# A change to a kernel

A Trainium2 kernel in Tile. Each change is traced through the code before it is run; then its result is given, and at the end why.

## The inputs

From the reference program:

~~~python
kernel_name = 'mk_adj_preln_d4_adj_128_2e8e9f'
~~~

The reference program's inputs, by name, type and shape:

~~~text
x: float32 [128, 128, 128]
adj: int32 [128, 128, 128]
L0_gnn_rel_weights: float32 [8, 128, 128]
L0_gnn_self_w: float32 [128, 128]
L0_gnn_self_b: float32 [128]
L0_gnn_ln_gamma: float32 [128]
L0_gnn_ln_beta: float32 [128]
L1_gnn_W1: float32 [64, 128]
L1_gnn_b1: float32 [64]
L1_gnn_g1: float32 [64]
L1_gnn_be1: float32 [64]
L1_gnn_W2: float32 [1, 64]
L1_gnn_b2: float32 [1]
L1_gnn_Wg: float32 [128, 128]
L1_gnn_bg: float32 [128]
L1_gnn_gg: float32 [128]
L1_gnn_beg: float32 [128]
L1_gnn_Wt: float32 [128, 256]
L1_gnn_bt: float32 [128]
L2_gnn_W: float32 [128, 128]
L2_gnn_b: float32 [128]
L2_gnn_a: float32 [64, 1]
L3_gnn_W: float32 [128, 128]
L3_gnn_a: float32 [256]
~~~

## The kernel

This version passes the check below. Parts that the changes do not touch are left out, as marked.

~~~python
import itertools
from contextlib import ExitStack
import concourse.bass as bass
import concourse.tile as tile
from concourse import mybir
from concourse.masks import make_identity
from concourse._compat import with_exitstack
F32 = mybir.dt.float32
I32 = mybir.dt.int32
BF16 = mybir.dt.bfloat16
U8 = mybir.dt.uint8
AF = mybir.ActivationFunctionType
OP = mybir.AluOpType
AX = mybir.AxisListType
P = 128
G = 4
EPS = 1e-5
BIG = 1.5e38
NEG12 = -9000000000000000.0
NEG_EDGE = -(2.0 ** 53)
KH = 32
KC = 8
ROW = P + 2 * KH
ON_POOL = {1, 3}
SHARED, ITS_K = 2, 7
BY_MAX = 0
FETCHED = 10
NT = KH // KC
KEPT = 5
ONE, TWO = 4, 2
LANDING = 3.0
HOPS, DEEP, ARRIVING, NEAR = 0.1, 0.25, 2.4, 0.025
LATE = {"SP": 0.0, "Pool": 0.02, "ACT": 0.1, "DVE": 0.08, "PE": 0.1}
RANK1 = {"small": 5.5, "on_all": -21, "parts": -20, "ref": 3, "sq": 3, "acc": 4, "both_t": 69.5, "fold": 22.5, "zero": 86.5, "xp": (25, 6.5),
         "xe": (-73.5, 2), "again": (30.5, -38), "pw": (38, -59), "xw": (84, 10.5), "load": 14,
         "mv": 80.5, "deg": -48, "nb": -5, "nbx": -10, "sd": 60, "rs": -7, "sdo": -40, "sdx": -20, "most": -70, "per": 38.5, "hn": 21.5, "hn3": 21.5, "share": -74.5, "pt": 14,
         "hT": -24, "pm": -81.5, "maskT": 22.5, "ph": 19, "hw": 36, "m8": -10.5, "po": -82, "mvo": 36,
         "rso": -75.5, "on": 62, "end": -58.5, "x": -53, "mvx": 54.5, "rsx": -54.5,
         "h1": (-13, -93.5),
         "dp": (0, 4, 8, 12), "d": (48.5, 10, -31.5, -34.5, -16.5, -63, -6, 36, 58.5, -27, -180, -50, -73.5, -31, 64, -37.5),
         "hp": (72.5, -76.5, 26, -8, 34.5, -30, -54, 43.5, 18.5, -53, 1, 6.5, -22, -157, -120, 31),
         "hs": (-114.5, -49, 10.5, -47, 55, -49, -39, -106, -123, 81, -8, -22, -42, -6.5, 17, -105),
         "st": (-5, 6.5, -4, -3.5, -137.5, -143, 69, -12.5, 117, -194.5, -100, 126, -35, -10.5, -62.5, 20.5),
         "abs": (-29.5, 55.5, -114, 8, 2, 59.5, -12.5, 6, -22, 21.5, 3.5, -62.5),
         "out0": (-10.5, -14, -143.5, 23.5), "out": (-10.5, 126, -63.5, 12.5)}
TAKEN = (("pt", "hT"), ("pm", "maskT"), ("ph", "hw"), ("po", "end"))
LANDED = {"load": 6.0, "out": 5.0, "out0": 5.0}
TINY = 2.0 ** -100
BUFS = {"y": 6, "x": 12, "off": 10, "st": 8, "mv2": 3, "rs2": 3, "nb2": 3, "h": 7, "hT2": 3, "v2": 3, "wr2": 7,
        "left2": 5, "right2": 5, "e0": 2, "e1": 2, "e2": 2, "e3": 2, "sums2": 3, "o2": 2, "mv3": 2, "rs3": 2,
        "nb3": 2, "hT3": 2, "v3": 2, "wr3": 3, "left3": 2, "right3": 2, "e": 2, "sums3": 3, "o3": 3, "ex": 3}
TILES = (("y", "lz", "po"), ("x", "lx", "out"), ("off", "off", "ps0 ps2 ps"), ("mv2", "mv2", "rs2"), ("rs2", "rs2", "h2"),
         ("h", "h2", "pt2"), ("h", "h3", "pt3"), ("hT2", "hT2", "pr2"), ("v2", "v2", "sp2"), ("wr2", "w12", "w0 w1 w2 w3"),
         ("left2", "left2", "ps0 ps2"), ("right2", "right2", "ps0 ps2"), ("e0", "e0", "w0"), ("e1", "e1", "w1"),
         ("e2", "e2", "w2"), ("e3", "e3", "w3"), ("o2", "o1", "x2"), ("mv3", "mv3", "rs3"), ("rs3", "rs3", "h3"),
         ("hT3", "hT3", "pr3"), ("v3", "v3", "sp3"), ("wr3", "w13", "pv"), ("left3", "left3", "ps"),
         ("right3", "right3", "ps"), ("e", "e", "pv"), ("o3", "o", "ex x3"), ("ex", "ex", "x4"))
EVERY = 16.7
RANK3 = {"off": 260, "y": 228, "yl": 425, "po": 78, "x1": -85, "mv2": 311, "rs2": 127, "h2": 106, "pt2": -67,
         "hT2": -32, "pr2": 29, "v2": -191, "w12": 226, "wr2": -506, "sp2": 154, "pe2": -472, "left2": -44,
         "right2": -400, "ps0": -41, "e0": -28, "e0m": -161, "w0": 61, "e1": 118, "e1m": -270, "w1": 25,
         "o1": -270, "ps2": -33, "e2": 78, "e2m": 74, "w2": 73, "e3": -271, "e3m": -457, "w3": -134, "o3": 98,
         "x2": -10, "mv3": -52, "rs3": -133, "h3": 71, "pt3": -106, "hT3": 27, "pr3": 92, "v3": -161, "w13": -36,
         "wr3": 125, "sp3": -261, "pe3": -83, "left3": 4, "right3": -32, "ps": -287, "e": 21, "em": -17,
         "pv": -160, "o": -8, "ex": 360, "x3": 119, "x4": 187, "out": 299, "lz": 146, "lx": -73}
JOIN3 = (20, 2, 0, 0, 1, 2, 28, 29, 0, 13, 49, 23, 67, 94, 51, 151,
         131, 78, 137, 199, 221, 127, 166, 143, 241, 183, 223, 276, 237, 165, 178, 294)
def _bcast(src, n):
    return bass.AP(tensor=src.tensor, offset=src.offset, ap=[[0, P], [1, n]])
def _weave(main, side, steps):
    due = 0.0
    for _ in main:
        due += steps
        while due >= 1:
            due -= 1
            next(side, None)
    for _ in side:
        pass
def _staggered(works, gap):
    flying, turn = [], 0
    while True:
        if turn % gap == 0 or not flying:
            flying += list(itertools.islice(works, 1))
            turn = 0
            if not flying:
                return
        turn += 1
        flying = [w for w in flying if next(w, works) is not works]
def _ranked(steps, limits, held, hop, within=0.0):
    named, place = {q[0]: q for q in steps}, {q[0]: n for n, q in enumerate(steps)}
    free, done, left = dict.fromkeys(LATE, 0.0), {}, {tag: [0.0] * n for tag, n in limits.items()}
    needs, reads, open_ = {}, {}, []
    for tag, at, readers in held:
        if at in named:
            of = needs.setdefault(at, {})
            of[tag] = of.get(tag, 0) + 1
            for r in readers:
                reads.setdefault(r, []).append(len(open_))
            open_.append([tag, len(readers), 0.0])
    ready, missing, since, followers = {e: [] for e in free}, {}, {}, {}
    for name, engine, cost, after, rank, begin, work in steps:
        after = [a for a in after if a in named]
        missing[name], since[name] = len(after), begin
        for a in after:
            followers.setdefault(a, []).append(name)
        if not after:
            ready[engine].append(name)
    plan = []
    while len(plan) < len(steps):
        best = None
        for engine, names in ready.items():
            could = []
            for name in names:
                start = max(free[engine], since[name])
                for tag, n in needs.get(name, {}).items():
                    start = max(start, sorted(left[tag])[n - 1] if len(left[tag]) >= n else 1e9)
                could.append((start, named[name][4], place[name], name))
            if could and (best is None or min(could)[0] < best[0]):
                first = min(could)[0]
                best = (first,) + min((c for c in could if c[0] <= first + within), key=lambda c: c[1:3])
        _, start, _, _, name = best
# ... lines 122 to 126 left out
        free[engine], done[name] = round(start + cost - LATE[engine], 2), round(start + cost, 2)
        if engine == "SP":
            done[name] += LANDED.get(name[0], LANDING if isinstance(name[0], str) else ARRIVING)
        elif name[0] == "hp":
            done[name] = round(done[name] + DEEP, 2)
# ... lines 132 to 144 left out
def tile_gnn_stack(ctx: ExitStack, tc: tile.TileContext, a: dict, out: bass.AP):
# ... lines 146 to 148 left out
    const = ctx.enter_context(tc.tile_pool(name="const", bufs=1))
    res = ctx.enter_context(tc.tile_pool(name="res", bufs=1))
    small = ctx.enter_context(tc.tile_pool(name="small", bufs=4))
# ... lines 152 to 169 left out
    def load(name, shape, src, pool=const):
# ... lines 171 to 181 left out
    HP = [dr.tile([P, NT, KC * P], F32, tag=f"hp{b}", name=f"hp{b}") for b in range(NB)]
    slots = [dr.tile([G, P, ROW], F32, tag=f"rows{n}", name=f"rows{n}") for n in range(2)]
# ... lines 184 to 191 left out
    def norm_stats(src, mv, rs):
        st = small.tile([P, G, 6], F32, name="lnst")
        for k in range(G):
            nc.vector.bn_stats(st[:, k, :], src[:, k, :])
        for k in range(G):
            nc.vector.bn_aggr(mv[:, k, :], st[:, k, :])
        rsqrt(rs, mv[:, :, 1])
    def norm(dst, src, mv, rs):
        for k in range(G):
            nc.vector.tensor_scalar(dst[:, k, :], src[:, k, :], mv[:, k, 0:1], rs[:, k:k + 1],
                                    op0=OP.subtract, op1=OP.mult)
    def pre_norm(pool, src, mv=None, rs=None, tag="hn", bufs=2):
        if mv is None:
            mv = small.tile([P, G, 2], F32, name="lnmv")
            rs = small.tile([P, G], F32, name="lnrs")
            norm_stats(src, mv, rs)
        h = pool.tile([P, G, P], F32, tag=tag, bufs=bufs, name="hn")
        norm(h, src, mv, rs)
        nc.vector.tensor_scalar(h, h, 0.0, None, op0=OP.max)
        return h
    def transpose(dst, src, func=AF.Copy):
        pt = sm("pt", "pt" if "pt" in banks else "sm")
        for k in range(G):
            nc.tensor.transpose(pt[:, k, :], src[:, k, :], ident)
        nc.scalar.activation(dst, pt, func)
    def over_group(t):
        return t[:, None, :].to_broadcast([P, G, P])
    def two_stages(general):
# ... lines 220 to 226 left out
        ahead_by = FETCHED - 2 * general
        with tc.tile_pool(name="c0", bufs=1) as c0, tc.tile_pool(name="p0", bufs=2) as p0:
            both = c0.tile([P, 2, P], F32, name="both")
            selfb = fixed([P, G, P], F32, name="selfb")
            XP = [psum.tile([P, 4, P], F32, tag=f"xp{n}", name=f"xp{n}") for n in range(2)]
            gamma, beta = c0.tile([P, P], F32, name="gamma"), XP[1][:, 2, :]
            H1 = {}
            steps = []
            taken = [("sm", (a, g), [(b, g)]) for g in range(NG) for a, b in TAKEN] + [("sm", "on_all", ["selfb"])] * general
            def step(name, engine, cost, after, rank, work):
                of, n = (name, 0) if isinstance(name, str) else name[:2]
                if of in RANK1:
                    per = 16 if of in ("d", "dp", "abs", "hp", "hs", "st") else 4 if of in ("out", "out0") else \
                        2 if of in ("xp", "xe", "again", "pw", "xw") else 1
                    at = n % per // NT if of == "dp" else n % per - (of == "abs") * (n % per // NT + 1) if per > 1 else name[2] if of == "h1" else 0
                    rank = 16 * (n // per) + (RANK1[of][at] if isinstance(RANK1[of], tuple) else RANK1[of])
                steps.append((name, engine, cost, after, rank, 0.0, work))
            XE, XW, diffs, linear, halves, stats = {}, {}, {}, {}, {}, {}
            def difference(i, ks=slice(0, KC), shared=False):
                b, t = divmod(i, NT)
                xe, k = XE[b // 2], b % 2
                on_pool = t in ON_POOL or shared
                if i not in diffs:
                    diffs[i] = room["d"].tile([P, 2, KC, P], F32, tag=f"d{t % 2}", bufs=2 - general, name="d")
                d = diffs[i][:, :, ks, :]
                k0, nk = ks.start, ks.stop - ks.start
                x = xe[:, k, 0:P] if on_pool else XP[b // 2 % 2][:, k, :]
                ahead = xe[:, k, 1 + KC * t + k0:]
                ahead = bass.AP(tensor=ahead.tensor, offset=ahead.offset,
                                ap=[list(ahead.ap[0]), [KH, 2], [1, nk], [1, P]])
                eng = nc.gpsimd if on_pool else nc.vector
                eng.tensor_tensor(d, ahead, x[:, None, None, :].to_broadcast([P, 2, nk, P]),
                                  OP.max if t == BY_MAX else OP.subtract)
            def products(i):
                d = diffs.pop(i).rearrange("p h k i -> p h (k i)")
                hp = linear[i] = big("hp").rearrange("p a b -> p (a b)")
                by_max = i % NT == BY_MAX
                for c in range(0, KC * P, 512):
                    for hh in range(2):
                        nc.tensor.matmul(hp[64 * hh:64 * hh + 64, c:c + 512], w1T2 if by_max else w1T,
                                         d[:, hh, c:c + 512], start=True, stop=not by_max, skip_group_check=True)
                    for hh in range(2 * by_max):
                        nc.tensor.matmul(hp[64 * hh:64 * hh + 64, c:c + 512], XW[i // NT // 2][:, i // NT % 2, :],
                                         both_t.rearrange("p h k i -> p h (k i)")[:, hh, c:c + 512],
                                         start=False, stop=True, skip_group_check=True)
            def evacuate(i):
                b, t = divmod(i, NT)
                if t % 2 == 0:
                    halves[b, t // 2] = held_z()
                if t == 0 and b % G == 0:
                    stats[b // G] = p0.tile([P, 2 * NT + 1, G, 6], F32, name="st")
                nc.scalar.copy(half_of(b, t), linear.pop(i))
            def half_of(b, t):
                return halves[b, t // 2][:, t % 2 * KC * P:(t % 2 + 1) * KC * P]
            def kept(b, half):
                to = HP[b][:, half * NT // 2:(half + 1) * NT // 2, :]
                nc.sync.dma_start(to.rearrange("p a b -> p (a b)"), halves[b, half])
            def statistics(i):
                b, t = divmod(i, NT)
                last = t == NT - 1
                hs, st = half_of(b, t), stats[b // G][:, :, b % G, :]
                nc.vector.bn_stats(st[:, 2 * t, :], hs[:, 0:512])
                nc.vector.bn_stats(st[:, 2 * t + 1, :], hs[:, 512:1024 - P * last])
                if last:
                    nc.vector.bn_stats(st[:, 2 * NT, :], hs[:, 1024 - P:])
            def of_group(g):
                return stats[g].rearrange("p a g (h f) -> p (a g h) f", h=2)
            def reference_mean():
                nc.gpsimd.tensor_scalar(less1, of_group(0)[:, 0, 1:2], -1.0, None, op0=OP.mult)
            def squared(g):
                nc.scalar.activation(of_group(g)[:, :, 0], of_group(g)[:, :, 1], AF.Square, bias=less1)
            def added_up(g):
                total = ST1.rearrange("p a b f -> p (a b f)")
                nc.gpsimd.tensor_tensor(total, total, stats.pop(g).rearrange("p a g f -> p (a g f)"), OP.add)
            def absolute(i):
                nc.scalar.activation(diffs[i], diffs[i], AF.Abs)
            def pairs(i):
                b, t = divmod(i, NT)
                n, by_max = b // 2, t == BY_MAX
                engine, cost, rank = ("Pool", 4.2, i - 3) if t in ON_POOL else ("DVE", 2.26, i - 2)
                free = [("again", n), ("d", i - 2), ("hp", i - 4 + 2 * general)]
                both_parts = [("d", i), ("dp", i)]
                if t == SHARED:
                    step(("dp", i), "Pool", 0.59, free, rank, lambda: difference(i, slice(ITS_K, KC), True))
                    step(("d", i), engine, 2.01, free, rank, lambda: difference(i, slice(0, ITS_K)))
                else:
                    step(("d", i), engine, cost, free, rank, lambda: difference(i))
                if not by_max:
                    step(("abs", i), "ACT", 1.92, both_parts, i - 1, lambda: absolute(i))
                step(("hp", i), "PE", 3.54 if by_max else 1.82,
                     (both_parts if by_max else [("abs", i)]) + [("hp", i - 1), ("hs", i - 2)] + [("xw", n)] * by_max,
                     i, lambda: products(i))
                step(("hs", i), "ACT", 1.0, [("hp", i), ("hs", i - 1)]
                     + [("st", i - 4 * NT), ("out", b - ahead_by // 2)] * (t % 2 == 0), i + 1, lambda: evacuate(i))
                step(("st", i), "DVE", 1.33 if t == NT - 1 else 1.28, [("hs", i), ("st", i - 1)]
                     + [("acc", b // G - 2)] * (t == 0 and b % G == 0), i + 2, lambda: statistics(i))
                if i == 0:
                    step("ref", "Pool", 0.23, [("st", 0)], 3, reference_mean)
                if t == NT - 1 and b % G == G - 1:
                    step(("sq", b // G), "ACT", 0.35, [("st", i), "ref"], i + 3, lambda: squared(b // G))
                    step(("acc", b // G), "Pool", 0.6, [("sq", b // G)], i + 4, lambda: added_up(b // G))
                if t == 1 and b < NB - G:
                    step(("out0", b), "SP", 0.4, [("hs", i)], i + 1.5, lambda: kept(b, 0))
                if t == NT - 1 and b < NB - G:
                    step(("out", b), "SP", 0.4, [("hs", i)], i + 1.5, lambda: kept(b, 1))
            def features(g, half):
                n = 2 * g + half
                s0 = 2 * NT * n - 5
                tiles = lambda m: [(of, i) for i in range(2 * NT * m, 2 * NT * m + 2 * NT) for of in ("d", "dp")]
                def turned():
                    for k in range(2):
                        nc.tensor.transpose(XP[half][:, k, :], H1[g][:, 2 * half + k, :], ident)
                def copied():
                    XE[n] = p0.tile([P, 2, P + 2 * KH], F32, name="xe", bufs=3)
                    nc.scalar.copy(XE[n][:, :, 0:P], XP[half][:, 0:2, :])
                def weighed():
                    for k in range(2):
                        nc.tensor.matmul(XP[half][:, 3, 64 * k:64 * k + 64], XE[n][:, k, 0:P], w1T, start=True, stop=True)
                def negated():
                    XW[n] = p0.tile([P, 2, 64], F32, name="xw", bufs=3)
                    nc.scalar.activation(XW[n], XP[half][:, 3, :].rearrange("p (k o) -> p k o", k=2), AF.Copy, scale=-1.0)
                step(("xp", n), "PE", 0.45, [("h1", g, half), ("xw", n - 2)] + tiles(n - 2), s0 + 0.5, turned)
                step(("xe", n), "ACT", 0.39, [("xp", n), ("pw", n - 3)] + tiles(n - 3), s0 + 0.6, copied)
                step(("again", n), "Pool", 0.29, [("xe", n)], s0 + 1,
                     lambda: nc.gpsimd.tensor_copy(XE[n][:, :, P:], XE[n][:, :, 0:2 * KH]))
                step(("pw", n), "PE", 0.66, [("xe", n)], s0 + 1.5, weighed)
                step(("xw", n), "ACT", 0.29, [("pw", n)] + [("hp", NT * b) for b in (2 * n - 6, 2 * n - 5)], s0 + 2, negated)
            def chain(g):
                bs = slice(g * G, g * G + G)
                s0 = G * NT * g - 31
                t = {}
                own = lambda *names: [(name, g) for name in names]
                def tile0(name, dtype=F32, **kw):
                    t[name] = room["chain"].tile([P, G, P], dtype, tag=name, name=name, **{"bufs": 2} | kw)
                    return t[name]
                def loaded():
                    nc.sync.dma_start(tile0("x", bufs=4 - general), a["x"][bs].rearrange("b t c -> t b c"))
                    nc.sync.dma_start(tile0("adj", I32, bufs=3 - general), a["adj"][bs].rearrange("b t s -> t b s"))
                def added():
                    nc.sync.dma_start(tile0("agg"), AGG[g])
                def moments(name):
                    st = small.tile([P, G, 6], F32, name="lnst")
                    mv = t["mv"] = MV1[:, g] if name == "MV1" else small.tile([P, G, 2], F32, name="lnmv")
                    src = t["x" if name == "MV1" else name]
                    for k in range(G):
                        nc.vector.bn_stats(st[:, k, :], src[:, k, :])
                    for k in range(G):
                        nc.vector.bn_aggr(mv[:, k, :], st[:, k, :])
                def deviation():
                    t["sd"] = small.tile([P, G], F32, name="lnsd")
                    nc.scalar.activation(t["sd"], t["mv"][:, :, 1], AF.Sqrt, bias=eps_c)
                def roots(last=False):
                    rs = t["rs"] = RS1[:, g] if last else small.tile([P, G], F32, name="lnrs")
                    nc.vector.reciprocal(rs, t["sd"])
                def shift():
                    t["nb"] = small.tile([P, G], F32, name="lnnb")
                    nc.gpsimd.tensor_tensor(t["nb"], t["mv"][:, :, 0], t["rs"], OP.mult)
                    nc.gpsimd.tensor_scalar(t["nb"], t["nb"], -1.0, None, op0=OP.mult)
                def masked():
                    nc.gpsimd.tensor_scalar(tile0("mask"), t["adj"], 1, None, op0=OP.is_equal)
                def degree():
                    t["deg"] = small.tile([P, G], F32, name="deg")
                    nc.vector.tensor_reduce(t["deg"], t["mask"] if general else M8[g], AX.X, OP.add)
                def at_least():
                    nc.gpsimd.tensor_scalar(t["deg"], t["deg"], 1e-6, None, op0=OP.max)
                def centred(ks=range(G - 1)):
                    if 0 in ks:
                        tile0("hn")
                    for k in ks:
                        if k == G - 1:
                            nc.gpsimd.tensor_scalar(t["hn"][:, k, :], t["x"][:, k, :], t["rs"][:, k:k + 1],
                                                    t["nb"][:, k:k + 1], op0=OP.mult, op1=OP.add)
                            continue
                        nc.scalar.activation(t["hn"][:, k, :], t["x"][:, k, :], AF.Relu, bias=t["nb"][:, k:k + 1],
                                             scale=t["rs"][:, k:k + 1])
                def shared():
                    src = t["mask"] if general else M8[g]
                    if not general:
                        tile0("mask")
                    for k in range(G):
                        nc.gpsimd.tensor_scalar(t["mask"][:, k, :], src[:, k, :], t["deg"][:, k:k + 1], None, op0=OP.mult)
                def turned(src):
                    t["pt"] = sm("pt")
                    for k in range(G):
                        nc.tensor.transpose(t["pt"][:, k, :], t[src][:, k, :], ident)
                def copied(name, src, func=AF.Copy):
                    nc.scalar.activation(tile0(name), t[src], func)
                def projected():
                    t["ph"] = sm("ph")
                    for k in range(G):
                        nc.tensor.matmul(t["ph"][:, k, :], t["hT"][:, k, :], both[:, 0, :], start=True, stop=True)
                def gathered():
                    po = t["po"] = sm("po")
                    if not general:
                        nc.tensor.matmul(po, ones3, s_parts[:, None, :].to_broadcast([3, G, P]), start=True,
                                         stop=False, skip_group_check=True)
                    for k in range(G):
                        nc.tensor.matmul(po[:, k, :], t["hT"][:, k, :], both[:, 1, :], start=general, stop=False,
                                         skip_group_check=True)
                        nc.tensor.matmul(po[:, k, :], t["maskT"][:, k, :], t["hw"][:, k, :], start=False, stop=True,
                                         skip_group_check=True)
                def joined():
                    nc.vector.tensor_tensor(t["po"], t["po"], t["agg"], OP.add)
                def scaled():
                    po = t["po"]
                    tile0("o")
                    for k in range(G):
                        nc.vector.scalar_tensor_tensor(t["o"][:, k, :], po[:, k, :], t["mv"][:, k, 0:1], gamma,
                                                       op0=OP.subtract, op1=OP.mult)
                    for k in range(G):
                        nc.vector.scalar_tensor_tensor(po[:, k, :], t["o"][:, k, :], t["rs"][:, k:k + 1], beta,
                                                       op0=OP.mult, op1=OP.add)
                def ended():
                    nc.vector.scalar_tensor_tensor(t["x"], t["po"], 0.0, t["x"], op0=OP.max, op1=OP.add)
                def h1(half):
                    if g not in H1:
                        H1[g] = room["chain"].tile([P, G, P], F32, name="h1", bufs=3)
                    for k in (2 * half, 2 * half + 1):
                        nc.scalar.activation(H1[g][:, k, :], t["x"][:, k, :], AF.Relu, bias=t["nb"][:, k:k + 1],
                                             scale=t["rs"][:, k:k + 1])
                step(("load", g), "SP", 1.0, [("h1", g - 2, 1), ("x", g - 2), ("xp", 2 * g - 5)] * (general or g > 3),
                     s0 - 2, loaded)
                if general:
                    step(("agg", g), "SP", 0.4, own("load"), s0 + 6, added)
                begun = own("load") + ([("rsx", 0)] if g == 1 else [("h1", g - 2, 1)])
                if general:
                    step(("mask", g), "Pool", 1.51, begun, s0 + 1, masked)
                step(("mv", g), "DVE", 1.13, begun, s0 + 3, lambda: moments("x"))
                step(("deg", g), "DVE", 0.67, own("mask" if general else "m8"), s0 + 3.1, degree)
                step(("sd", g), "ACT", 0.32, own("mv"), s0 + 4, deviation)
                step(("rs", g), "DVE", 0.15, own("sd"), s0 + 5, roots)
                step(("nb", g), "Pool", 0.46, own("rs"), s0 + 6, shift)
                step(("most", g), "Pool", 0.25, own("deg"), s0 + 5.1, at_least)
                step(("per", g), "DVE", 0.15, own("most"), s0 + 7, lambda: nc.vector.reciprocal(t["deg"], t["deg"]))
                step(("hn", g), "ACT", 1.24, own("nb"), s0 + 7, centred)
                step(("hn3", g), "Pool", 0.54, own("hn"), s0 + 7, lambda: centred((G - 1,)))
                step(("share", g), "Pool", 1.9, own("per"), s0 + 9, shared)
                step(("pt", g), "PE", 0.65, own("hn3"), s0 + 9, lambda: turned("hn"))
                step(("hT", g), "ACT", 0.6, own("pt"), s0 + 9.5, lambda: copied("hT", "pt", AF.Relu))
                step(("pm", g), "PE", 0.65, own("share", "hT"), s0 + 11, lambda: turned("mask"))
                step(("maskT", g), "ACT", 0.59, own("pm"), s0 + 12, lambda: copied("maskT", "pt"))
                step(("ph", g), "PE", 1.17, own("hT") + ["small"], s0 + 11.1, projected)
                step(("hw", g), "ACT", 0.59, own("ph"), s0 + 13, lambda: copied("hw", "ph"))
                step(("m8", g), "Pool", 0.61, begun, s0 + 11,
                     lambda: nc.gpsimd.tensor_scalar(M8[g], t["adj"], 2, 0, op0=OP.min, op1=OP.max))
                step(("po", g), "PE", 2.6, own("maskT", "hw") + ["parts"], s0 + 14, gathered)
                if general:
                    step(("o", g), "DVE", 0.68, own("po", "agg"), s0 + 15, joined)
                step(("mvo", g), "DVE", 1.13, own("o" if general else "po"), s0 + 15.1, lambda: moments("po"))
                step(("sdo", g), "ACT", 0.32, own("mvo", "rs"), s0 + 16, deviation)
                step(("rso", g), "DVE", 0.15, own("sdo", "hn3"), s0 + 17, roots)
                step(("on", g), "DVE", 1.75, own("rso") + ["on_all"], s0 + 20, scaled)
                step(("end", g), "DVE", 0.68, own("on"), s0 + 21, ended)
                step(("x", g), "SP", 0.4, own("end"), s0 + 21.1, lambda: nc.sync.dma_start(X[g], t["x"]))
                step(("mvx", g), "DVE", 1.13, own("end"), s0 + 21.1, lambda: moments("MV1"))
                step(("sdx", g), "ACT", 0.32, own("mvx", "rso"), s0 + 22, deviation)
                step(("rsx", g), "DVE", 0.15, own("sdx", "on", "m8"), s0 + 23, lambda: roots(True))
                step(("nbx", g), "Pool", 0.46, own("rsx"), s0 + 24, shift)
                for half in range(2):
                    step(("h1", g, half), "ACT", 0.86, own("nbx") + [("xp", 2 * g - 5)] + [("h1", g, 0)] * half,
                         s0 + 25 + half, lambda half=half: h1(half))
            found = {}
            zero = c0.tile([P, ROW], F32, name="zero")
            nc.gpsimd.memset(zero, 0.0)
            w1T = fixed([P, 64], F32, name="w1T")
            def small_loads():
# ... lines 493 to 496 left out
                if not general:
# ... lines 498 to 503 left out
            def on_all():
                if general:
# ... lines 506 to 525 left out
            both_t = c0.tile([P, 2, KC, P], F32, name="both_t")
            def no_scores():
                for r in slots:
                    nc.sync.dma_start(r.rearrange("g i r -> i g r"), zero[:, None, :].to_broadcast([P, G, ROW]))
            def both_tokens():
# ... lines 531 to 535 left out
                nc.vector.tensor_tensor(both_t, ahead, ident[:, None, None, :].to_broadcast([P, 2, KC, P]), OP.add)
            fold = fixed([P, 2, 64], F32, name="fold")
            def folds():
                for hh in range(2):
                    nc.gpsimd.tensor_tensor(fold[:, hh, :], ident[:, 0:64], ident[:, 64:128], OP.add)
            step("small", "ACT", 2.7, [], -199, small_loads)
            step("on_all", "PE", 0.6, ["small", ("pt", 0)], -98, on_all)
            if general:
                step("selfb", "ACT", 0.6, ["on_all"], -98, in_group)
            else:
                nc.gpsimd.memset(ones3, 1.0)
                nc.gpsimd.memset(ST1, 0.0)
                step("parts", "DVE", 1.7, ["small"], -20, in_parts)
            step("both_t", "DVE", 2.6, ["small", ("mv", 0), ("deg", 0)], -12, both_tokens)
            step("fold", "Pool", 0.5, [("again", 0)], 99, folds)
            step("zero", "SP", 1.0, [("load", 3), ("x", 0)], 99, no_scores)
            def relations():
                with tc.tile_pool(name="cr", bufs=1) as cr, tc.tile_pool(name="pr", bufs=1) as pr:
                    relw = load("relw", [P, 6, P], a["rel_w"][2:8].rearrange("r c d -> c r d"), pool=cr)
# ... lines 555 to 557 left out
                    for g in range(NG):
# ... lines 559 to 564 left out
                        hT = pr.tile([P, G, P], F32, name="hT")
                        transpose(hT, pre_norm(pr, x))
# ... lines 567 to 570 left out
                        for k in range(G):
# ... lines 572 to 574 left out
                            for r0 in (0, 3):
                                ph = sm("ph")
                                nc.tensor.matmul(ph[:, 0:3, :], hT[:, k, :], relw[:, r0:r0 + 3, :], start=True, stop=True)
                                hw = pr.tile([P, G, P], F32, name="hw")
                                nc.scalar.copy(hw[:, 0:3, :], ph[:, 0:3, :])
                                pa = sm("pa")
                                for r in range(3):
                                    nc.tensor.matmul(pa[:, r, :], mask[:, r0 + r, :], hw[:, r, :], start=True, stop=True)
                                    nc.tensor.matmul(pa[:, 3, r:r + 1], mask[:, r0 + r, :], ones[:, 0:1], start=True, stop=True)
                                rdeg = small.tile([P, 3], F32, name="rdeg")
# ... lines 585 to 590 left out
            if general:
                nc.gpsimd.memset(ST1, 0.0)
                with tc.manual_schedule():
                    for work in _ranked(steps, {"sm": 2}, taken, HOPS, NEAR):
# ... lines 595 to 598 left out
            if not general:
                room["d"] = ctx.enter_context(tc.tile_pool(name="spare", bufs=1, side="right"))
            ring = early_ring.enter_context(tc.tile_pool(name="ring", bufs=1, side="right"))
            if not general:
# ... lines 603 to 618 left out
            def upper_pool(name):
                upper.close()
                return upper.enter_context(tc.tile_pool(name=name, bufs=1, side="right", reuse_waits="tile"))
# ... lines 622 to 640 left out
            if not general:
# ... lines 642 to 649 left out
            in_upper = [] if general else ["upper"]
            if not general:
                g = NG - 1
                step("upper", "SP", 0.8, [("xp", 2 * g), ("xp", 2 * g + 1), ("h1", g, 0), ("h1", g, 1), ("x", g)], NT * NB, upper_fetches)
                step("spare", "SP", 0.8, ["fetch", ("hp", NT * NB - 1)], NT * NB, spare_fetches)
            step("fetch", "SP", 0.8, [("hs", NT * NB - 2), ("st", NT * NB - 2 * NT), ("out", NB - G - 1)] + in_upper, NT * NB, first_fetches)
            later = []
            def in_const(name, *parts, n=P, shape=None):
                t = fixed(shape or [P, n], F32, name=name)
                later.extend((place(t), src) for place, src in parts)
# ... lines 660 to 682 left out
            for n, (dst, src) in enumerate(later * (not general)):
                step(("const", n), "SP", 1.2, [("out", 8 + 2 * n)], NT * (8 + 2 * n) + 2,
                     lambda dst=dst, src=src: nc.sync.dma_start(dst, src))
            with tc.manual_schedule():
                for work in _ranked(steps, {"sm": 2}, taken, HOPS, NEAR):
                    work()
        with tc.tile_pool(name="bn", bufs=1) as bn:
# ... lines 690 to 700 left out
            def fold_sum(tot):
                pf = sm("pf")
                nc.tensor.matmul(pf[:, 0, 0:1], fold.rearrange("p a b -> p (a b)"), tot, start=True, stop=True)
# ... lines 704 to 732 left out
        with tc.tile_pool(name="c1", bufs=1, reuse_waits="tile") as c1, \
                tc.tile_pool(name="p1", bufs=2, reuse_waits="tile") as p1:
# ... lines 735 to 737 left out
            def lent(turn, name, n):
                if general:
# ... lines 740 to 744 left out
            def refill(b):
                if general:
# ... lines 747 to 808 left out
            def slot(b):
# ... lines 810 to 852 left out
                if b == G + 1 and not general:
                    room["turns"] = upper_pool("turns")
                now(b, "s")
            def chain(turn):
# ... lines 857 to 864 left out
                def turned(name, src):
                    t[name] = sm("pt")
                    for k in range(G):
                        nc.tensor.transpose(t[name][:, k, :], src[:, k, 0:P], ident)
                def copied(name, src):
                    t[name] = lent(turn, name, ("hT", "aT", "yT").index(name))
# ... lines 871 to 875 left out
                def again():
# ... lines 877 to 894 left out
                def less_max():
                    e = t["e"]
                    mx = small.tile([P, G], F32, name="mx")
                    nc.vector.tensor_reduce(mx, e, AX.X, OP.max)
                    nc.vector.tensor_tensor(e, e, mx[:, :, None].to_broadcast([P, G, P]), OP.subtract)
                def summed():
                    t["sums"] = small.tile([P, G], F32, name="sums")
# ... lines 902 to 905 left out
                def joined():
                    nc.vector.tensor_tensor(t["x1"], t["x1"], t["po"], OP.add)
# ... lines 908 to 922 left out
                values = lambda tag="sm": product("po", lambda k: t["hT"][:, k, :], lambda k: wtxT, tag)
# ... lines 924 to 926 left out
                if last < 2:
                    at(s1, "s", to_rows)
                    at(s1, "s", again)
                    at(s1 + 2 - last, "s", from_rows)
                else:
                    at(s1 - 4, "s", again)
                    at(s1 - 1, "s", to_rows)
                    at(s1, "s", from_rows)
                if last == 0:
                    plan = ((0, "e", normed), (0, "p", lambda: turned("pt", t["h"])), (0, "l", folded),
                            (1, "am", lambda: copied("hT", "pt")), (1, "p", lambda: turned("put", t["u"])),
# ... lines 938 to 943 left out
                elif last == 1:
                    plan = ((-3, "k", normed), (-2, "p", lambda: turned("pt", t["h"])), (-2, "k", folded),
                            (-2, "l", lambda: turned("put", t["u"])), (-1, "am", lambda: copied("hT", "pt")),
# ... lines 947 to 950 left out
                else:
                    plan = ((-4, "k", normed), (-3, "p", lambda: turned("pt", t["h"])),
                            (-3, "a", lambda: copied("hT", "pt")), (-3, "k", folded),
# ... lines 954 to 968 left out
            def brief():
                t, end = {}, 3 * G
                searched = end + 9 + 3 * NG
# ... lines 972 to 983 left out
                def transposed():
                    pt = t["pt"] = sm("pwt")
                    for i, wx in enumerate((w2x, w3x)):
                        nc.tensor.transpose(pt[:, i, :], wx[:, 0:P], ident)
                    nc.tensor.matmul(pt[:, 2, 0:8], b_2c[:, 0:1].to_broadcast([P, P]), a2.rearrange("p a b -> p (a b)"),
                                     start=True, stop=True)
                def copied():
                    for i in range(2):
                        nc.scalar.copy(t[f"wt{i}"], t["pt"][:, i, :])
                    nc.scalar.copy(t["add_b"], t["pt"][:, 2, 0:8])
# ... lines 994 to 1012 left out
                def one_row():
                    t["pm"] = sm("pm")
                    nc.tensor.transpose(t["pm"][0:1, 0, :], t["tops"][:, NG:NG + 1], ident)
                def decided():
                    above, bound = (t["tops"][0:1, NG + n:NG + n + 1] for n in (1, 2))
                    nc.vector.tensor_reduce(above, t["pm"][0:1, 0, :], AX.X, OP.max)
# ... lines 1019 to 1039 left out
                at(end, "a", scratch)
                at(end, "p", transposed)
                at(end + 1, "am", copied)
                at(end + 1, "p", products)
                at(end + 2, "l", squares)
                at(end + 3, "p", sums)
                at(end + 4, "l", compared)
                at(end + 1, "l", joined)
                for n in range(3):
                    at(end + 5 + n, "l", lambda n=n: piece(n))
                at(end + 8, "l", owners)
                for g in range(NG):
                    at(end + 9 + 3 * g, "l", lambda g=g: highest(g))
# ... lines 1053 to 1055 left out
            with tc.manual_schedule():
                for turn in range(NG):
                    chain(turn)
                if not general:
# ... lines 1060 to 1077 left out
    def last_stage():
        nonlocal psum, banks
        with tc.tile_pool(name="c2", bufs=1) as c2, tc.tile_pool(name="p2", bufs=5) as p2, \
                tc.tile_pool(name="psum3", bufs=1, space=bass.MemoryType.PSUM) as own:
            psum = own
            banks = {"pe": 3, "pt": 2, "sm": 2, "pv": 1}
            w2_2, w_3 = w2x[:, 0:P], w3x[:, 0:P]
            def spread(w, av, n):
                pt = sm("pwt")
                nc.tensor.transpose(pt[:, 0, :], w, ident)
                wt = c2.tile([P, P], F32, name=f"wt{n}")
                nc.scalar.copy(wt, pt[:, 0, :])
# ... lines 1090 to 1102 left out
            parts = c2.tile([3, 4], F32, name="parts")
            nc.vector.memset(parts, 0.0)
            for n in range(3):
# ... lines 1106 to 1108 left out
                nc.vector.scalar_tensor_tensor(parts, one, ident[0:3, n:n + 1], parts, op0=OP.mult, op1=OP.add)
            b_rows = c2.tile([3, 4, P], BF16, name="b_rows")
            nc.vector.tensor_copy(b_rows, parts[:, :, None].to_broadcast([3, 4, P]))
            three = c2.tile([3, P], BF16, name="three")
            nc.vector.memset(three, 1.0)
            def softmax(pes, sums=None):
                mx = small.tile([P, len(pes), 4], F32, name=f"mx{len(pes)}")
# ... lines 1116 to 1130 left out
            def projected(x, w):
                mv = small.tile([P, G, 2], F32, name="lnmv")
                rs = small.tile([P, G], F32, name="lnrs")
                norm_stats(x, mv, rs)
                yield
                h = p2.tile([P, G, P], F32, name="h")
                norm(h, x, mv, rs)
                yield
                hT = p2.tile([P, G, P], F32, name="hT")
                transpose(hT, h, AF.Relu)
                yield
                pr = sm("pr")
                for k in range(G):
                    nc.tensor.matmul(pr[:, k, :], hT[:, k, :], w, start=True, stop=True)
                yield hT, pr
# ... lines 1146 to 1150 left out
            def group(g):
# ... lines 1152 to 1161 left out
                po = sm("po")
                for k in range(G):
                    nc.tensor.matmul(po[:, k, :], yT[:, k, :], wtyT, start=True, stop=True)
                nc.vector.tensor_tensor(x, x, po, OP.add)
# ... lines 1166 to 1168 left out
                hT, pr = got[0]
# ... lines 1170 to 1175 left out
                for k0 in range(0, G, 2):
                    pes = []
                    for k in (k0, k0 + 1):
                        pe = sm("pe", "pe")
                        nc.tensor.matmul(pe, hT[:, k, :], A_i2, start=True, stop=False, skip_group_check=True)
                        for hd in range(4):
                            nc.tensor.matmul(pe[:, hd, :], A_j2[:, hd, :], hT[:, k, :], start=False,
# ... lines 1183 to 1200 left out
                    sums = small.tile([P, 2, 4, 1], F32, name="sums2")
# ... lines 1202 to 1209 left out
                hT, pr = got[0]
# ... lines 1211 to 1213 left out
                nc.tensor.matmul(pe, A_j3[:, 0, :], hT, start=True, stop=False, skip_group_check=True)
                for k in range(G):
                    nc.tensor.matmul(pe[:, k, :], hT[:, k, :], A_i3[:, 0, :], start=False, stop=False,
# ... lines 1217 to 1219 left out
                sums = small.tile([P, 1, G], F32, name="sums3")
# ... lines 1221 to 1239 left out
    with tc.If(nc.values_load(bounded, min_val=0, max_val=1) > 0) as cmp, \
            tc.tile_pool(name="p3", bufs=1, reuse_waits="tile") as p3, \
            tc.tile_pool(name="ps3", bufs=1, space=bass.MemoryType.PSUM, reuse_waits="tile") as ps3:
# ... lines 1243 to 1249 left out
        def attention(n_th, g, fourth):
# ... lines 1251 to 1269 left out
            def load(name, src):
# ... lines 1271 to 1274 left out
            else:
                step("lz", "SP", 0.4, (), lambda: load("y", Z[g]))
                step("lx", "SP", 0.4, (), lambda: load("x", X[g]))
# ... lines 1278 to 1285 left out
            def rest():
                po = bank("po")
                for k in range(G):
                    nc.tensor.matmul(po[:, k, :], t["y"][:, k, :], wtyT, start=True, stop=True)
            step("po", "PE", 1.10, ("yl",), rest, takes=("po",))
            step("x1", "DVE", 0.68, ("po",) + lx, lambda: nc.vector.tensor_tensor(t["x"], t["x"], t["po"], OP.add),
                 last=("po",))
            def layer(n, heads, wx, first):
                q = lambda name: name + str(n)
                N = P + 2 * heads
                mv, rs, nb = q("mv"), q("rs"), q("nb")
                def moments():
                    st = sb("st", [P, G, 6])
                    sb(mv, [P, G, 2])
                    for k in range(G):
                        nc.vector.bn_stats(st[:, k, :], t["x"][:, k, :])
                    for k in range(G):
                        nc.vector.bn_aggr(t[mv][:, k, :], st[:, k, :])
                def root():
                    rsqrt(sb(rs, [P, G]), t[mv][:, :, 1])
                    nc.gpsimd.tensor_tensor(sb(nb, [P, G]), t[mv][:, :, 0], t[rs], OP.mult)
                    nc.gpsimd.tensor_scalar(t[nb], t[nb], -1.0, None, op0=OP.mult)
                def normed():
                    h = sb("h", [P, G, P])
                    for k in range(G):
                        nc.scalar.activation(h[:, k, :], t["x"][:, k, :], AF.Relu, bias=t[nb][:, k:k + 1],
                                             scale=t[rs][:, k:k + 1])
                def turned():
                    pt = bank(q("pt"))
                    for k in range(G):
                        nc.tensor.transpose(pt[:, k, :], t["h"][:, k, :], ident)
                def projected():
# ... lines 1318 to 1322 left out
                    for k in range(G):
                        nc.tensor.matmul(pr[:, k // 2, k % 2, :], t[q("hT")][:, k, :], wx, start=not first,
# ... lines 1325 to 1370 left out
                step(mv, "DVE", 1.26, ("x1",) if first else ("x2",), moments)
                step(rs, "Pool", 1.85, (mv,), root)
                step(q("h"), "ACT", 1.65, (rs,), normed)
                step(q("pt"), "PE", 0.65, (q("h"),), turned, takes=(q("pt"),))
                step(q("hT"), "ACT", 0.59, (q("pt"),), lambda: nc.scalar.copy(sb(q("hT"), [P, G, P]), t[q("pt")]),
                     last=(q("pt"),))
                step(q("pr"), "PE", 1.50 if first else 1.15, (q("hT"),), projected, takes=("2" + q("pr"),))
# ... lines 1378 to 1456 left out
        with tc.manual_schedule():
# ... lines 1458 to 1462 left out
            for work in _ranked(steps, {"one": ONE, "two": TWO} | BUFS, held, HOPS):
# ... lines 1464 to 1470 left out
        with tc.If(nc.values_load(flag, min_val=0, max_val=1) > 0):
# ... lines 1472 to 1501 left out
~~~

## The check

Each version is built for the chip and then run in the instruction-level simulator with its race detector on. The run must end, and the outputs must be finite and agree with the reference within bounds. A version can fail by a data race, a semaphore race, a deadlock, NaN or inf, wrong values, a read of memory that it has not written, or a refusal by the build. The simulator fills memory that was never written with NaN and refuses most reads of bytes that still belong to an earlier tile. Tile gives a tile its slot at its first write; tiles of one tag take their slots in the order in which the code first writes them, while other ready work may be reordered; a deadlock over slots is found when the kernel is built.

## Change 1, to the kernel above

~~~diff
--- before.py
+++ after.py
@@ -304,7 +304,7 @@
                 b, t = divmod(i, NT)
                 n, by_max = b // 2, t == BY_MAX
                 engine, cost, rank = ("Pool", 4.2, i - 3) if t in ON_POOL else ("DVE", 2.26, i - 2)
-                free = [("again", n), ("d", i - 2), ("hp", i - 4 + 2 * general)]
+                free = [("again", n), ("d", i - 2), ("hp", i - 4 - 2 * (t % 2) * (not general) + 2 * general)]
                 both_parts = [("d", i), ("dp", i)]
                 if t == SHARED:
                     step(("dp", i), "Pool", 0.59, free, rank, lambda: difference(i, slice(ITS_K, KC), True))
~~~

### Trace

1. One hunk, in `pairs(i)`. The wait list `free` of steps `("d", i)` and `("dp", i)` changes. When `general` is false and `t` is odd, the product that must be planned first goes from `("hp", i-4)` to `("hp", i-6)`. Even `t` keeps `i-4`; `general` keeps `i-2`. No shape, index, engine or PSUM bank changes. The buffers concerned are the SBUF tiles of tags `d0` and `d1`.

2. Which slot does `d(i)` take? `room["d"].tile([P, 2, KC, P], F32, tag=f"d{t % 2}", bufs=2 - general)`. With `general` false each tag has 2 slots. Tag `d1` serves i = 1, 3, 5, 7, 9: tiles 1 and 3 fill both slots, tile 5 needs tile 1's slot, tile 7 needs tile 3's. So `d(i)` always takes over from `d(i-4)`.

3. Who reads `d(i-4)` last? `absolute` rewrites it in place, then `products(i-4)` pops it and its matmuls read it. The last accessor is step `("hp", i-4)`. The old entry was exactly that step, and with `general` (one slot) it was `i-2`, again the last reader. The new odd entry, `hp(i-6)`, is the reader of the tile before that one in the tag.

4. Does another edge put `hp(i-4)` before `d(i)`? The remaining entries are `("again", n)` and `("d", i-2)`. `d(i-2)` leads to `d(i-4)` and `hp(i-8)`, never to `hp(i-4)`. `again` for n leads to `xe(n)`, which waits for the `d`/`dp` tiles of n-3 and for `xp(n)` with tiles of n-2, and those are `d`, not `hp`. No path guarantees it.

5. Is the slot modelled elsewhere? `_ranked(steps, {"sm": 2}, taken, HOPS, NEAR)` limits only tag `sm`; `taken` holds `TAKEN` pairs and, with `general` only, `on_all`. Tags `d0`/`d1` are absent, so the planner counts no d slots.

6. What does the order decide? The steps run as `for work in _ranked(...): work()` inside `tc.manual_schedule()`, so plan order is code order. If `d(i)` is planned before `hp(i-4)`, the first write of the third tile of `d1` comes while both slots are held by tiles whose last reads are not yet written. That is a slot cycle, found at the build, if `hp(i-4)` also waits, through its inputs or an engine's fixed order, for Pool work planned behind `d(i)`.

7. Does the plan invert the pair? First trip, with time 0 at `again(0)`: Pool runs `d(1)` 0–4.2, `d(3)` and `dp(2)` to about 9, so `d(5)` starts near 9. `hp(0)` starts near 2.5, takes 3.54, and `hp(1)` starts near 6. No inversion there if ACT and DVE are unloaded.

8. Next, `d(7)` starts near 13.2 to 13.8; `hp(3)` waits for `abs(3)`, which ends near 11. The margin is about 2 us, and any queueing on ACT, PE or DVE uses it up.

9. A middle trip, costs per group of four b. Pool: 16 tiles give 4*(8.4 + 0.59) = 36, plus about 5.4 of chain and `acc`, 41.4. ACT: 4*(3*1.92 + 4) = 39, plus about 7.4, less 0.1 per step, near 42. DVE: 37.8 + 7.1, less 0.08 per step, near 41.5. PE: 36 + about 7, less `LATE`, near 40. All four are level, so queues form: `po` holds PE for 2.6, `on` holds DVE for 1.75, `hn` holds ACT for 1.24. `hp(i-4)` waits also for `hs(i-6)` and `hp(i-5)`, and `hp` of t = 0 takes 3.54. When these fall behind, Pool is now free to start `d(i)` first; it needs only `hp(i-6)`. Ranks break ties only within 0.025.

10. Last trips: chain work thins out and the constraint may not bind. Over all tiles one inversion that closes such a cycle suffices. The exact plan depends on left-out lines 122–126 and 132–144, so it cannot be computed fully.

11. Could it become a race or stale data? `XE` slots still wait for `d`/`dp` of n-3, and tile dependencies order overlapping accesses. Those suspicions close.

12. Weighing: the dropped edge is the only one tying reuse of a `d1` slot to its last reader, the planner does not count those slots, and the engines are evenly loaded. At least one `d(i)` planned ahead of `hp(i-4)` is likely, and the forecast is a slot deadlock when the kernel is built. It would pass if the plan never inverts the pair.

Verdict before the run: it deadlocks (chance of passing: 22 in 100).

### Result

The version deadlocked.

~~~text
DeadlockException: Deadlock detected!
Tile d_2472 (needed by I-2473, InstTensorTensor from kernel.py::258) is waiting for a slot of tag 'd1' of pool 'spare' (bufs=2); all of that tag's slots are held by d_2404, d_2440.
If the tiles on a line above must be live at the same time, raise bufs= for their tag or give some of them another tag.
  line 1498, in kernel: with tile.TileContext(nc) as tc:
~~~

## Why change 1 failed

Another version passed the same check. Against the failing version (the hunks that bear on the fault; one other is left out):

~~~diff
--- before.py
+++ after.py
@@ -304,7 +307,7 @@
                 b, t = divmod(i, NT)
                 n, by_max = b // 2, t == BY_MAX
                 engine, cost, rank = ("Pool", 4.2, i - 3) if t in ON_POOL else ("DVE", 2.26, i - 2)
-                free = [("again", n), ("d", i - 2), ("hp", i - 4 - 2 * (t % 2) * (not general) + 2 * general)]
+                free = [("again", n), ("d", i - 2), ("hp", i - 4 + 2 * general)]
                 both_parts = [("d", i), ("dp", i)]
                 if t == SHARED:
                     step(("dp", i), "Pool", 0.59, free, rank, lambda: difference(i, slice(ITS_K, KC), True))
~~~

The message names pool 'spare', tag 'd1', bufs=2. `room["d"]` is that pool when `general` is false, and `tag=f"d{t % 2}", bufs=2 - general` gives odd tiles two slots. Tile i therefore takes over the slot of tile i-4. The last reader of tile i-4 is step `("hp", i-4)`, whose `products` runs the matmuls over `d`.

The change made odd tiles wait only for `("hp", i-6)`. `_ranked` is called with `{"sm": 2}`, so it counts no d slots, and `free` is the only guard. At some i the planner put `("d", i)` ahead of `("hp", i-4)`.

Under `tc.manual_schedule()` each engine issues its steps in plan order. The `tensor_tensor` that first writes d_2472 (I-2473) then comes while d_2404 and d_2440 hold both slots. They are likely tiles i-4 and i-2; d_2404 cannot be released, likely because its last reader waits, through its inputs or an engine's fixed order, for Pool work planned behind the blocked write. The rule of two slots per tag comes from the code and the message. The step index is not printed.

The repair line `("hp", i - 4 + 2 * general)` puts the reader back before the takeover and cures the cause. The passing kernel had the same edge. One other hunk of the passing version is not printed, so its effect cannot be read here; the edge restored without it is the original kernel, which passed.

On a chip. The build stops while the instructions are being ordered, so no program exists and nothing reaches a chip.

The trace in hindsight. The forecast was right and reached the real cause. Steps 2 to 6 decided it: slot reuse at i-4, last reader `hp(i-4)`, no other path, no d count in `_ranked`, fixed plan order on each engine. The result settles the doubt of steps 7 to 10: at least one inversion occurs. Those steps could only estimate it, since part of `_ranked` is left out.

Step 9 is false in two sums. "near 41.5" for DVE: 37.76 + 7.09 less 34 × 0.08 is 42.1. "near 40" for PE: 36 + 7.29 less 24 × 0.1 is 40.9. The conclusion of level loads stands.

To carry over. When a planner's wait list is the only guard of a tag's slots, because the planner does not count the tag itself, check that each takeover still waits for the last use of the tile whose slot it takes: here, the last reader of the tile `bufs` allocations earlier in that tag.
